# A change to a kernel

A Trainium2 kernel in Tile. Each change is traced through the code before it is run; then its result is given, and at the end why.

## The kernel

This version passes the check below. Lines that stand in the diff are not repeated here, as marked.

~~~python
import math
from contextlib import ExitStack
import concourse.bass as bass
import concourse.tile as tile
from concourse import mybir
from concourse.masks import make_identity
from concourse._compat import with_exitstack
F32 = mybir.dt.float32
AF = mybir.ActivationFunctionType
ALU = mybir.AluOpType
AX = mybir.AxisListType
P = 128
LN_EPS = 1e-05
DEN_EPS = 1e-06
GATE_MIN = 0.25
def bcast(ap, n):
    shape = list(ap.shape)
    return ap.unsqueeze(len(shape)).to_broadcast(shape + [n])
@with_exitstack
def kernel_body(
    ctx: ExitStack,
    tc: tile.TileContext,
    query: bass.AP,
    wqk: bass.AP,
    wv: bass.AP,
    wo: bass.AP,
    router_w: bass.AP,
    router_b: bass.AP,
    w1: bass.AP,
    w3: bass.AP,
    w2: bass.AP,
    c0: bass.AP,
    wmod0: bass.AP,
    wqkvw: bass.AP,
    wout: bass.AP,
    Wr: bass.AP,
    br: bass.AP,
    W1: bass.AP,
    W2: bass.AP,
    c1: bass.AP,
    wmod1: bass.AP,
    out: bass.AP,
):
    nc = tc.nc
    B, S, D = query.shape
    E0, _, F = w1.shape
    E1 = W1.shape[0]
    H = wqk.shape[1] // 2
    DH = wv.shape[1] // H
    KD = D // P
    NT = S // P
    NF = F // P
    HB = B // 2
    NG = 4
    GW = D // NG
    HD = 4
    NH1 = D // NG // HD
    RB = S // NH1
# ... lines 59 to 67 stand in the diff
        return psum.tile([P, D], F32, tag="o", name=name, bufs=2)
    def ps_m(shape, name):
        return psum.tile(shape, F32, tag="m", name=name, bufs=2)
    x = [xpool.tile([P, NT, D], F32, tag=f"x{b}", name=f"x{b}") for b in range(B)]
    nc.sync.dma_start(x[0], query[0].rearrange("(t p) d -> p t d", p=P))
    ident = const.tile([P, P], F32, name="ident")
    make_identity(nc, ident)
    ones = const.tile([P, P], F32, name="ones")
    nc.gpsimd.memset(ones, 1.0)
    tri = const.tile([P, P], F32, name="tri")
    nc.gpsimd.affine_select(
# ... lines 79 to 95 stand in the diff
    nc.sync.dma_start(Wr_sb, Wr.rearrange("(k p) e -> p k e", p=P))
    rb_sb = const.tile([P, E0], F32, name="rb_sb")
# ... lines 98 to 105 stand in the diff
            nc.sync.dma_start(cT, c.rearrange("(k p) b -> p k b", p=P))
            wm = mp.tile([P, KD, 6 * D], F32, tag="wm", name=f"wm{l}")
# ... lines 108 to 209 stand in the diff
        wv_sb = ap.tile([P, KD, H * DH], F32, tag="wv", name="wv_sb", bufs=1)
        nc.sync.dma_start(wv_sb, wv.rearrange("(k p) n -> p k n", p=P))
        NJ = H * DH // P
        wo_sb = ap.tile([P, NJ, D], F32, tag="wo", name="wo_sb", bufs=1)
        nc.sync.dma_start(wo_sb, wo.rearrange("(j p) d -> p j d", p=P))
        for b in range(1, B):
            nc.sync.dma_start(x[b], query[b].rearrange("(t p) d -> p t d", p=P))
# ... lines 217 to 224 stand in the diff
                    nc.tensor.matmul(
                        pq[:, t, :], hT[:, k, t * P : (t + 1) * P], wqk_sb[:, k, :],
                        start=(k == 0), stop=(k == KD - 1),
                    )
            th = ap.tile([P, NT, 2 * H], F32, tag="th", name=f"th{b}")
            nc.scalar.activation(th, pq, AF.Tanh)
            cs = ap.tile([P, NT, 2, 2 * H], F32, tag="cs", name=f"cs{b}")
            nc.scalar.activation(cs[:, :, 0, :], th, AF.Sin, bias=halfpi, scale=math.pi / 4)
            nc.scalar.activation(cs[:, :, 1, :], th, AF.Sin, scale=math.pi / 4)
            pd = ps_m([P, NT, 2, H], f"pd{b}")
            for t in range(NT):
                for u in range(t + 1):
                    nc.tensor.matmul(
                        pd[:, t], tri if u == t else ones, cs[:, u, :, H:],
                        start=(u == 0), stop=(u == t),
                    )
            ab = ap.tile([P, NT, 2, H], F32, tag="ab", name=f"ab{b}")
            rd = ap.tile([P, NT, H], F32, tag="rd", name=f"rd{b}")
            for i in range(2):
                nc.vector.tensor_mul(ab[:, :, i, :], cs[:, :, i, :H], pd[:, :, i, :])
            nc.vector.tensor_add(rd, ab[:, :, 0, :], ab[:, :, 1, :])
            nc.vector.tensor_scalar(rd, rd, DEN_EPS, None, ALU.add)
            nc.vector.reciprocal(rd, rd)
            for i in range(2):
                nc.vector.tensor_mul(ab[:, :, i, :], cs[:, :, i, :H], rd)
            carry = {}
            for t in range(NT):
                hdT = ap.tile([P, NJ, P], F32, tag="hdT", name=f"hdT{b}_{t}")
                for g in range(H // HG):
                    pv = ps_h(f"pv{b}_{t}_{g}")
                    for k in range(KD):
                        nc.tensor.matmul(
                            pv, hT[:, k, t * P : (t + 1) * P], wv_sb[:, k, g * 512 : (g + 1) * 512],
                            start=(k == 0), stop=(k == KD - 1),
                        )
                    kv = ap.tile([P, 2, HG, DH], F32, tag="kv", name=f"kv{b}_{t}_{g}", bufs=5)
                    for i in range(2):
                        nc.vector.tensor_mul(
                            kv[:, i],
                            pv.rearrange("p (h e) -> p h e", h=HG),
                            bcast(cs[:, t, i, H + g * HG : H + (g + 1) * HG], DH),
                        )
                    hd = []
                    for i in range(2):
                        pc = ps_h(f"pc{b}_{t}_{g}_{i}")
                        if t > 0:
                            nc.tensor.matmul(
                                pc, ones, carry[g][:, i].rearrange("p h e -> p (h e)"),
                                start=True, stop=False,
                            )
                        nc.tensor.matmul(
                            pc, tri, kv[:, i].rearrange("p h e -> p (h e)"),
                            start=(t == 0), stop=True,
                        )
                        hi = ap.tile([P, HG, DH], F32, tag=f"hd{i}", name=f"hd{b}_{t}_{g}_{i}")
                        nc.vector.tensor_mul(
                            hi,
                            pc.rearrange("p (h e) -> p h e", h=HG),
                            bcast(ab[:, t, i, g * HG : (g + 1) * HG], DH),
                        )
                        hd.append(hi)
                    if t == 0:
                        carry[g] = kv
                    elif t < NT - 1:
                        sums = ap.tile([P, 2, HG, DH], F32, tag="sums", name=f"sums{b}_{t}_{g}", bufs=4)
                        nc.gpsimd.tensor_tensor(sums, carry[g], kv, ALU.add)
                        carry[g] = sums
                    nc.vector.tensor_add(hd[0], hd[0], hd[1])
                    heads = hd[0].rearrange("p h e -> p (h e)")
                    pt = ps_m([P, 4, P], f"pht{b}_{t}_{g}")
                    for j in range(4):
                        nc.tensor.transpose(pt[:, j, :], heads[:, j * P : (j + 1) * P], ident)
                    nc.scalar.copy(hdT[:, 4 * g : 4 * g + 4, :], pt)
                po = ps_o(f"poa{b}_{t}")
                for j in range(NJ):
                    nc.tensor.matmul(
                        po, hdT[:, j, :], wo_sb[:, j, :], start=(j == 0), stop=(j == NJ - 1),
# ... lines 302 to 409 stand in the diff
        wq_sb.rearrange("p k i w c -> p k (i w c)"), wqkvw.rearrange("(k p) n -> p k n", p=P)
    )
    wout_sb = ap1.tile([P, KD, D], F32, tag="wout", name="wout_sb", bufs=1)
    nc.sync.dma_start(wout_sb, wout.rearrange("(k p) d -> p k d", p=P))
    GH = NH1 // 2
# ... lines 415 to 423 stand in the diff
            for gh in range(2):
                nm = f"{half}_{i}_{gh}"
                q = ap1.tile([P, NH1, NG * CW], F32, tag="q", name=f"q{nm}")
                for hb in range(NH1 // 4):
                    pq = ps_m([P, 4, NG, CW], f"pqk{nm}_{hb}")
                    for hh in range(4):
                        h = hb * 4 + hh
                        for k in range(KD):
                            nc.tensor.matmul(
                                pq[:, hh],
                                hT[:, k, h].rearrange("p b r -> p (b r)"),
                                wq_sb[:, k, i, :, gh * CW : (gh + 1) * CW],
                                start=(k == 0),
                                stop=(k == KD - 1),
                            )
                    nc.scalar.copy(
                        q[:, hb * 4 : hb * 4 + 4, :], pq.rearrange("p h w c -> p h (w c)")
                    )
                qv = q.rearrange("p h (w g d) -> p w d g h", w=NG, d=HD)
                full = [P, GC, NH1, NH1]
                for gc in range(GH // GC):
                    gs = slice(gc * GC, (gc + 1) * GC)
                    nm2 = f"{nm}_{gc}"
                    s = ap1.tile(full, F32, tag="s", name=f"s{nm2}")
                    for d in range(HD):
                        dst = s
                        if d:
                            dst = ap1.tile(full, F32, tag="pr", name=f"pr{nm2}_{d}")
                        nc.vector.tensor_tensor(
                            dst,
                            bcast(qv[:, 0, d, gs, :], NH1),
                            qv[:, 1, d, gs, :].unsqueeze(2).to_broadcast(full),
                            ALU.mult,
                        )
                        yield
                        if d:
                            nc.vector.tensor_add(s, s, dst)
                            yield
                    m = ap1.tile([P, GC, NH1], F32, tag="mx", name=f"mx{nm2}")
                    nc.vector.tensor_reduce(m, s, AX.X, ALU.max)
                    yield
                    nc.vector.tensor_tensor(s, s, bcast(m, NH1), ALU.subtract)
                    yield
                    nc.scalar.activation(s, s, AF.Exp, scale=HD ** -0.5)
                    nc.vector.tensor_reduce(m, s, AX.X, ALU.add)
                    nc.vector.reciprocal(m, m)
                    yield
                    g0 = gh * GH + gc * GC
                    oc = o[:, :, g0 * HD : (g0 + GC) * HD]
                    ov = oc.rearrange("p h (g d) -> p g d h", d=HD)
                    for d in range(HD):
                        pr = ap1.tile(full, F32, tag="pr", name=f"pv{nm2}_{d}")
                        nc.vector.tensor_tensor(
                            pr, s, qv[:, 2, d, gs, :].unsqueeze(2).to_broadcast(full), ALU.mult
                        )
                        yield
                        nc.vector.tensor_reduce(ov[:, :, d, :], pr, AX.X, ALU.add)
                        yield
                    o4 = oc.rearrange("p h (g d) -> p h g d", d=HD)
                    nc.vector.tensor_tensor(o4, o4, bcast(m.rearrange("p g h -> p h g"), HD), ALU.mult)
                    w0 = 3 * CW + gc * GC * HD
                    nc.vector.tensor_mul(oc, oc, q[:, :, w0 : w0 + GC * HD])
                    yield
            owT = ap1.tile([P, KD, HB, NH1, RQ], F32, tag="owT", name=f"owT{half}_{i}", bufs=4)
            for hb in range(NH1 // 4):
                pt = ps_m([GW, 4, P], f"pot{half}_{i}_{hb}")
                for hh in range(4):
                    nc.tensor.transpose(pt[:, hh, :], o[:, hb * 4 + hh, :], ident)
                pv = pt.rearrange("c h (b r u) -> c u b h r", b=HB, u=NG)
                for u in range(NG):
                    nc.scalar.copy(
                        owT[(u % 2) * GW : (u % 2 + 1) * GW, u // 2, :, hb * 4 : hb * 4 + 4, :],
                        pv[:, u],
                    )
                yield
            owTs.append(owT)
# ... lines 500 to 506 stand in the diff
                    nc.tensor.matmul(
                        po, owTs[i][:, k, t].rearrange("p h r -> p (h r)"), wout_sb[:, k, :],
# ... lines 509 to 533 stand in the diff
    import concourse.tile as _tile
    from concourse import mybir as _mybir
    from concourse.bass_utils import run_bass_kernel_spmd as _run
    a = {k: _np.asarray(v) for k, v in inputs.items()}
    H, D, DH = a["L0_attn_W_V"].shape
    ins = {
        "query": a["L0_attn_query"],
        "wqk": _np.concatenate([a["L0_attn_W_Q"][:, :, 0].T, a["L0_attn_W_K"][:, :, 0].T], axis=1),
        "wv": a["L0_attn_W_V"].transpose(1, 0, 2).reshape(D, H * DH),
        "wo": a["L0_attn_W_O"].transpose(2, 1, 0).reshape(H * DH, D),
        "router_w": a["L0_ffn_router_w"],
        "router_b": a["L0_ffn_router_b"],
        "w1": a["L0_ffn_w1"],
        "w3": a["L0_ffn_w3"],
        "w2": a["L0_ffn_w2"],
        "c0": a["L0_c"].T,
        "wmod0": a["L0_wmod"],
        "wqkvw": a["L1_attn_w_qkvw"],
        "wout": a["L1_attn_w_out"],
        "Wr": a["L1_ffn_Wr"],
        "br": a["L1_ffn_br"],
        "W1": a["L1_ffn_W1"],
        "W2": a["L1_ffn_W2"],
        "c1": a["L1_c"].T,
        "wmod1": a["L1_wmod"],
    }
    nc = _bacc.Bacc("TRN2", target_bir_lowering=False, num_devices=1)
    arrays, args = {}, []
    for name, v in ins.items():
        v = _np.ascontiguousarray(v)
        arrays[f"in_{name}_dram"] = v
        args.append(
            nc.dram_tensor(f"in_{name}_dram", v.shape, _mybir.dt.from_np(v.dtype), kind="ExternalInput").ap()
        )
    shape = a["L0_attn_query"].shape
    args.append(nc.dram_tensor("out_0_dram", shape, F32, kind="ExternalOutput").ap())
    with _tile.TileContext(nc) as tc:
        kernel_body(tc, *args)
    r = _run(nc, [arrays], core_ids=[0])
    return r.results[0]["out_0_dram"]
~~~

## The check

Each version is built for the chip and then run in the instruction-level simulator with its race detector on. The run must end, and the outputs must be finite and agree with the reference within bounds. A version can fail by a data race, a semaphore race, a deadlock, NaN or inf, wrong values, a read of memory that it has not written, or a refusal by the build. The simulator fills memory that was never written with NaN and refuses most reads of bytes that still belong to an earlier tile. Tile gives a tile its slot at its first write; tiles of one tag take their slots in the order in which the code first writes them, while other ready work may be reordered; a deadlock over slots is found when the kernel is built.

## Change 1, to the kernel above

~~~diff
--- before.py
+++ after.py
@@ -59,9 +59,10 @@
     RQ = RB // NG
     const = ctx.enter_context(tc.tile_pool(name="const", bufs=1))
     xpool = ctx.enter_context(tc.tile_pool(name="x", bufs=1))
-    wpool = ctx.enter_context(tc.tile_pool(name="w", bufs=4))
+    wpool = ctx.enter_context(tc.tile_pool(name="w", bufs=5))
     wk = ctx.enter_context(tc.tile_pool(name="wk", bufs=2))
     psum = ctx.enter_context(tc.tile_pool(name="psum", bufs=2, space=bass.MemoryType.PSUM))
+    dram = ctx.enter_context(tc.tile_pool(name="dram", bufs=1, space=bass.MemoryType.DRAM))
     def ps_h(name):
         return psum.tile([P, 512], F32, tag="h", name=name, bufs=4)
     def ps_o(name):
@@ -79,17 +80,25 @@
         out=tri, in_=ones, pattern=[[1, P]], compare_op=ALU.is_ge, fill=0.0,
         base=0, channel_multiplier=-1,
     )
-    sel = const.tile([B, B, P], F32, name="sel")
-    nc.gpsimd.memset(sel, 1.0)
-    nc.gpsimd.affine_select(
-        out=sel, in_=sel, pattern=[[-1, B], [0, P]], compare_op=ALU.is_equal, fill=0.0,
-        base=0, channel_multiplier=1,
-    )
     halfpi = const.tile([P, 1], F32, name="halfpi")
     nc.gpsimd.memset(halfpi, math.pi / 2)
     desc = const.tile([P, E1], F32, name="desc")
     for e in range(E1):
         nc.gpsimd.memset(desc[:, e : e + 1], float(E1 - e))
+    low = const.tile([P, E1, E1], F32, name="low")
+    nc.gpsimd.memset(low, 1.0)
+    nc.gpsimd.affine_select(
+        out=low, in_=low, pattern=[[1, E1], [-1, E1]], compare_op=ALU.is_ge, fill=0.0,
+        base=0, channel_multiplier=0,
+    )
+    TH = HB * NT
+    JMAX = 2 * TH + E0 - 1
+    iota_i = const.tile([P, JMAX], mybir.dt.int32, name="iota_i")
+    nc.gpsimd.iota(iota_i, pattern=[[1, JMAX]], base=0, channel_multiplier=0)
+    iota = const.tile([P, JMAX], F32, name="iota")
+    nc.vector.tensor_copy(iota, iota_i)
+    thr = const.tile([P, TH], F32, name="thr")
+    nc.vector.tensor_scalar(thr, iota[:, :TH], float(P), None, ALU.mult)
     rw_sb = const.tile([P, KD, E0], F32, name="rw_sb")
     nc.sync.dma_start(rw_sb, router_w.rearrange("(k p) e -> p k e", p=P))
     Wr_sb = const.tile([P, KD, E1], F32, name="Wr_sb")
@@ -98,8 +107,7 @@
     nc.sync.dma_start(rb_sb, router_b.partition_broadcast(P))
     br_sb = const.tile([P, E1], F32, name="br_sb")
     nc.sync.dma_start(br_sb, br.partition_broadcast(P))
-    modT = []
-    grow = const.tile([B, 4, D], F32, name="grow")
+    modT, mrows = [], []
     with tc.tile_pool(name="mod", bufs=2) as mp:
         for l, (c, wmod) in enumerate(((c0, wmod0), (c1, wmod1))):
             cT = mp.tile([P, KD, B], F32, tag="cT", name=f"cT{l}")
@@ -108,102 +116,78 @@
             nc.sync.dma_start(wm, wmod.rearrange("(k p) n -> p k n", p=P))
             sc = mp.tile([P, KD, B], F32, tag="sc", name=f"sc{l}")
             nc.scalar.activation(sc, cT, AF.Silu)
-            pm = ps_m([P, 4, KD, B], f"pmod{l}")
-            for j, col in enumerate((0, 1, 3, 4)):
-                for k in range(KD):
-                    for kk in range(KD):
-                        nc.tensor.matmul(
-                            pm[:, j, k, :],
-                            wm[:, kk, col * D + k * P : col * D + (k + 1) * P],
-                            sc[:, kk, :],
-                            start=(kk == 0),
-                            stop=(kk == KD - 1),
-                        )
-            mt = const.tile([P, 4, KD, B], F32, name=f"modT{l}")
-            nc.vector.tensor_copy(mt, pm)
-            for j in (1, 3):
-                nc.vector.tensor_scalar(mt[:, j], mt[:, j], 1.0, None, ALU.add)
-            modT.append(mt)
-            pg = ps_h(f"pgate{l}")
-            for g, col in enumerate((2, 5)):
+            rows = mp.tile([B, 6, D], F32, tag="rows", name=f"rows{l}")
+            flat = rows.rearrange("b c d -> b (c d)")
+            for n in range(3):
+                pr = ps_h(f"pmod{l}_{n}")
                 for kk in range(KD):
                     nc.tensor.matmul(
-                        pg[:B, g * D : (g + 1) * D],
-                        sc[:, kk, :],
-                        wm[:, kk, col * D : (col + 1) * D],
-                        start=(kk == 0),
-                        stop=(kk == KD - 1),
-                    )
-            sgn = mp.tile([B, 2 * D], F32, tag="sgn", name=f"sgn{l}")
-            nc.vector.tensor_scalar(sgn, pg[:B, :], 0.0, 2.0, ALU.is_ge, ALU.mult)
-            mag = mp.tile([B, 2 * D], F32, tag="mag", name=f"mag{l}")
-            nc.scalar.activation(mag, pg[:B, :], AF.Abs)
-            nc.vector.tensor_scalar(mag, mag, GATE_MIN, None, ALU.max)
-            nc.vector.scalar_tensor_tensor(
-                grow[:, 2 * l : 2 * l + 2, :].rearrange("b g d -> b (g d)"),
-                sgn, -1.0, mag, ALU.add, ALU.mult,
-            )
-    def gate_rows(j, b):
-        pg = ps_m([P, D], f"pgr{j}_{b}")
-        nc.tensor.matmul(pg, sel[:, b, :], grow[:, j, :], start=True, stop=True)
-        g = wk.tile([P, D], F32, tag="gate", name=f"gate{j}_{b}", bufs=5)
-        nc.scalar.copy(g, pg)
+                        pr[:B, :], sc[:, kk, :], wm[:, kk, n * 512 : (n + 1) * 512],
+                        start=(kk == 0), stop=(kk == KD - 1),
+                    )
+                nc.vector.tensor_copy(flat[:, n * 512 : (n + 1) * 512], pr[:B, :])
+            for j in (1, 4):
+                nc.vector.tensor_scalar(rows[:, j], rows[:, j], 1.0, None, ALU.add)
+            for j in (2, 5):
+                sgn = mp.tile([B, D], F32, tag="sgn", name=f"sgn{l}_{j}")
+                nc.vector.tensor_scalar(sgn, rows[:, j], 0.0, 2.0, ALU.is_ge, ALU.mult)
+                mag = mp.tile([B, D], F32, tag="mag", name=f"mag{l}_{j}")
+                nc.scalar.activation(mag, rows[:, j], AF.Abs)
+                nc.vector.tensor_scalar(mag, mag, GATE_MIN, None, ALU.max)
+                nc.vector.scalar_tensor_tensor(rows[:, j], sgn, -1.0, mag, ALU.add, ALU.mult)
+            md = dram.tile([B, 6, D], F32, name=f"md{l}")
+            nc.sync.dma_start(md, rows)
+            mrows.append(md)
+            pm = ps_m([P, 2, KD, B], f"pmT{l}")
+            for j in range(2):
+                for k in range(KD):
+                    nc.tensor.transpose(pm[:, j, k, :], rows[:, j, k * P : (k + 1) * P], ident[:B, :B])
+            mt = const.tile([P, 2, KD, B], F32, name=f"modT{l}")
+            nc.vector.tensor_copy(mt, pm)
+            modT.append(mt)
+    def mod_rows(l, j, n, b, name):
+        g = wk.tile([P, n, D], F32, tag=f"rows{n}", name=f"{name}{l}_{b}", bufs=5 if n == 1 else 2)
+        nc.sync.dma_start(g, mrows[l][b, j : j + n, :].partition_broadcast(P))
         return g
-    def norm_T(l, j, b, dst):
-        st = wk.tile([P, NT, 6], F32, tag="st", name=f"st{l}_{j}_{b}")
-        mv = wk.tile([P, NT, 2], F32, tag="mv", name=f"mv{l}_{j}_{b}")
+    def stats(b, nm):
+        st = wk.tile([P, NT, 6], F32, tag="st", name=f"st{nm}")
+        mv = wk.tile([P, NT, 2], F32, tag="mv", name=f"mv{nm}")
         for t in range(NT):
             nc.vector.bn_stats(st[:, t, :], x[b][:, t, :])
             nc.vector.bn_aggr(mv[:, t, :], st[:, t, :])
-        v = wk.tile([P, NT], F32, tag="var", name=f"var{l}_{j}_{b}")
+        v = wk.tile([P, NT], F32, tag="var", name=f"var{nm}")
         nc.vector.tensor_scalar(v, mv[:, :, 1], LN_EPS, None, ALU.add)
-        r = wk.tile([P, NT], F32, tag="rstd", name=f"rstd{l}_{j}_{b}")
+        r = wk.tile([P, NT], F32, tag="rstd", name=f"rstd{nm}")
         nc.scalar.activation(r, v, AF.Sqrt)
         nc.vector.reciprocal(r, r)
-        n = wk.tile([P, NT], F32, tag="newton", name=f"newton{l}_{j}_{b}")
+        n = wk.tile([P, NT], F32, tag="newton", name=f"newton{nm}")
         nc.vector.scalar_tensor_tensor(n, r, -0.5, r, ALU.mult, ALU.mult)
         nc.vector.tensor_mul(n, n, v)
         nc.vector.scalar_tensor_tensor(r, n, 1.5, r, ALU.add, ALU.mult)
-        xn = wk.tile([P, NT, D], F32, tag="xn", name=f"xn{l}_{j}_{b}", bufs=1)
+        return mv, r
+    def norm_T(l, b, dst):
+        mv, r = stats(b, f"{l}_{b}")
+        xn = wk.tile([P, NT, D], F32, tag="xn", name=f"xn{l}_{b}", bufs=1)
         for t in range(NT):
             nc.vector.tensor_scalar(
                 xn[:, t, :], x[b][:, t, :], mv[:, t, 0:1], r[:, t : t + 1],
                 ALU.subtract, ALU.mult,
             )
         for k in range(KD):
-            pt = ps_m([P, NT, P], f"pt{l}_{j}_{b}_{k}")
+            pt = ps_m([P, NT, P], f"pt{l}_{b}_{k}")
             for t in range(NT):
                 nc.tensor.transpose(pt[:, t, :], xn[:, t, k * P : (k + 1) * P], ident)
             flat = pt.rearrange("p t q -> p (t q)")
             if len(dst.shape) == 4:
                 flat = flat.rearrange("p (h r) -> p h r", h=dst.shape[2])
             nc.scalar.activation(
-                dst[:, k],
-                flat,
-                AF.Identity,
-                bias=modT[l][:, 2 * j, k, b : b + 1],
-                scale=modT[l][:, 2 * j + 1, k, b : b + 1],
+                dst[:, k], flat, AF.Identity,
+                bias=modT[l][:, 0, k, b : b + 1], scale=modT[l][:, 1, k, b : b + 1],
             )
-    def residual(po, gate, b, t, name, scale=None):
-        tmp = wk.tile([P, D], F32, tag="tmp", name=name, bufs=4)
-        if scale is None:
-            nc.vector.tensor_mul(tmp, po, gate)
-        else:
-            nc.vector.scalar_tensor_tensor(tmp, po, scale, gate, ALU.mult, ALU.mult)
+    def residual(po, gate, b, t, name):
+        tmp = wk.tile([P, D], F32, tag="tmp", name=name, bufs=2)
+        nc.vector.tensor_mul(tmp, po, gate)
         nc.gpsimd.tensor_tensor(x[b][:, t, :], x[b][:, t, :], tmp, ALU.add)
-    def load_expert(l, e):
-        parts = ((w1, "k"), (w3, "k"), (w2, "f")) if l == 0 else ((W1, "k"), (W2, "f"))
-        tiles = []
-        for n, (src, kind) in enumerate(parts):
-            wt = wpool.tile([P, KD * F], F32, tag="w", name=f"w{l}_{e}_{n}")
-            if kind == "k":
-                view = wt.rearrange("p (k f) -> p k f", k=KD)
-                nc.sync.dma_start(view, src[e].rearrange("(k p) f -> p k f", p=P))
-            else:
-                view = wt.rearrange("p (f d) -> p f d", f=NF)
-                nc.sync.dma_start(view, src[e].rearrange("(f p) d -> p f d", p=P))
-            tiles.append(view)
-        return tiles
     with tc.tile_pool(name="at0", bufs=2) as ap:
         wqk_sb = ap.tile([P, KD, 2 * H], F32, tag="wqk", name="wqk_sb", bufs=1)
         nc.sync.dma_start(wqk_sb, wqk.rearrange("(k p) n -> p k n", p=P))
@@ -217,8 +201,8 @@
         HG = 512 // DH
         for b in range(B):
             hT = ap.tile([P, KD, S], F32, tag="hT0", name=f"hT0_{b}")
-            norm_T(0, 0, b, hT)
-            ga = gate_rows(0, b)
+            norm_T(0, b, hT)
+            ga = mod_rows(0, 2, 1, b, "ga")[:, 0]
             pq = ps_m([P, NT, 2 * H], f"pq{b}")
             for t in range(NT):
                 for k in range(KD):
@@ -302,108 +286,230 @@
                     )
                 residual(po, ga, b, t, f"ra{b}_{t}")
     fp = ctx.enter_context(tc.tile_pool(name="ffn", bufs=2))
-    def first_max(v, E, name):
-        m = wk.tile([P, NT], F32, tag="rm", name=f"m{name}", bufs=4)
+    SYNC = mybir.DependencyInfo(mybir.DependencyClass.Sync, mybir.DependencyReason.DATA)
+    SPE = mybir.EngineType.SP
+    PAD = TH // 2
+    def first_max(v, E, m, o, name):
         nc.vector.tensor_reduce(m, v, AX.X, ALU.max)
-        o = wk.tile([P, NT, E], F32, tag="ro", name=f"o{name}", bufs=4)
         nc.vector.tensor_tensor(o, v, bcast(m, E), ALU.is_equal)
         nc.vector.tensor_mul(o, o, desc[:, :E].unsqueeze(1).to_broadcast([P, NT, E]))
         k = wk.tile([P, NT], F32, tag="rm", name=f"k{name}", bufs=4)
         nc.vector.tensor_reduce(k, o, AX.X, ALU.max)
         nc.vector.tensor_tensor(o, o, bcast(k, E), ALU.is_equal)
-        return o, m
-    def route(l, i, b, hT):
-        E = E0 if l == 0 else E1
-        r_sb, b_sb = (rw_sb, rb_sb) if l == 0 else (Wr_sb, br_sb)
-        pl = ps_m([P, NT, E], f"pl{l}_{b}")
-        for t in range(NT):
-            for k in range(KD):
-                nc.tensor.matmul(
-                    pl[:, t, :], hT[:, k, i, t * P : (t + 1) * P], r_sb[:, k, :],
-                    start=(k == 0), stop=(k == KD - 1),
-                )
-        z = wk.tile([P, NT, E], F32, tag="z", name=f"z{l}_{b}")
-        nc.vector.tensor_tensor(z, pl, b_sb.unsqueeze(1).to_broadcast([P, NT, E]), ALU.add)
-        gt = fp.tile([P, NT, E], F32, tag="gt", name=f"gt{l}_{b}", bufs=5)
-        if l == 0:
-            s = wk.tile([P, NT], F32, tag="rs", name=f"s{b}")
-            nc.vector.tensor_reduce(s, z, AX.X, ALU.max)
-            nc.vector.tensor_tensor(z, z, bcast(s, E), ALU.subtract)
-            nc.scalar.activation(z, z, AF.Exp)
-            nc.vector.tensor_reduce(s, z, AX.X, ALU.add)
-            nc.vector.reciprocal(s, s)
-            nc.vector.tensor_mul(z, z, bcast(s, E))
-            o1, _ = first_max(z, E, f"a{b}")
-            z2 = wk.tile([P, NT, E], F32, tag="z2", name=f"z2_{b}")
-            nc.vector.scalar_tensor_tensor(z2, o1, -2.0, z, ALU.mult, ALU.add)
-            o2, _ = first_max(z2, E, f"b{b}")
-            nc.vector.tensor_add(o1, o1, o2)
-            nc.vector.tensor_mul(z, z, o1)
-            nc.vector.tensor_reduce(s, z, AX.X, ALU.add)
-            nc.vector.reciprocal(s, s)
-            nc.vector.tensor_mul(gt, z, bcast(s, E))
-        else:
-            nc.scalar.activation(z, z, AF.Exp, scale=-1.0)
-            nc.vector.tensor_scalar(z, z, 1.0, None, ALU.add)
-            nc.vector.reciprocal(z, z)
-            o, m = first_max(z, E, f"c{b}")
-            nc.vector.tensor_mul(gt, o, bcast(m, E))
-        return gt
-    loaded = {}
-    def ffn(l, batches, order, nxt, pump):
-        hT = fp.tile([P, KD, HB, S], F32, tag="hT", name=f"hTf{l}_{batches[0]}")
-        gates, gts = [], []
-        for i, b in enumerate(batches):
-            norm_T(l, 1, b, hT[:, :, i, :])
-            gates.append(gate_rows(2 * l + 1, b))
-            gts.append(route(l, i, b, hT))
-        for n, e in enumerate(order):
-            if (l, e) not in loaded:
-                loaded[l, e] = load_expert(l, e)
-            ws = loaded.pop((l, e))
-            for i, b in enumerate(batches):
-                if i == 1:
-                    after = (l, order[n + 1]) if n + 1 < len(order) else nxt
-                    if after == (l, e):
-                        loaded[after] = ws
-                    elif after is not None:
-                        loaded[after] = load_expert(*after)
-                gT = []
-                for f in range(NF):
-                    fs = slice(f * P, (f + 1) * P)
-                    p1 = ps_h(f"p1_{l}_{e}_{b}_{f}")
+    class Moe:
+        def __init__(self, l, batches):
+            self.l, self.batches = l, batches
+            self.nm = nm = f"{l}_{batches[0]}"
+            self.E = E0 if l == 0 else E1
+            self.C = 2 if l == 0 else 1
+            self.J = self.C * TH + self.E - 1
+            self.hs = dram.tile([self.J * P, D], F32, name=f"hs{nm}")
+            self.ys = dram.tile([self.J * P, D], F32, name=f"ys{nm}")
+        def route(self):
+            l, E, C, nm = self.l, self.E, self.C, self.nm
+            r_sb, b_sb = (rw_sb, rb_sb) if l == 0 else (Wr_sb, br_sb)
+            ht = fp.tile([P, TH, D], F32, tag="ht", name=f"ht{nm}", bufs=1)
+            acc = [
+                fp.tile([P, PAD + TH, E], F32, tag=f"acc{i}", name=f"acc{i}_{nm}", bufs=1)
+                for i in range(3)
+            ]
+            for a in acc:
+                nc.gpsimd.memset(a[:, :PAD, :], 0.0)
+            ch = [fp.tile([P, TH, E], F32, tag=f"ch{i}", name=f"ch{i}_{nm}", bufs=1) for i in range(C)]
+            self.gp = [fp.tile([P, TH], F32, tag=f"gp{i}", name=f"gp{i}_{nm}", bufs=2) for i in range(C)]
+            for i, b in enumerate(self.batches):
+                bm = f"{l}_{b}"
+                ts_ = slice(i * NT, (i + 1) * NT)
+                ss = mod_rows(l, 3, 2, b, "ss")
+                mv, r = stats(b, f"f{bm}")
+                for t in range(NT):
+                    h = ht[:, i * NT + t, :]
+                    nc.vector.scalar_tensor_tensor(
+                        h, x[b][:, t, :], mv[:, t, 0:1], ss[:, 1], ALU.subtract, ALU.mult
+                    )
+                    nc.vector.scalar_tensor_tensor(h, h, r[:, t : t + 1], ss[:, 0], ALU.mult, ALU.add)
+                yield
+                hT = fp.tile([P, KD, S], F32, tag="hTr", name=f"hTr{bm}", bufs=1)
+                for k in range(KD):
+                    pt = ps_m([P, NT, P], f"ptr{bm}_{k}")
+                    for t in range(NT):
+                        nc.tensor.transpose(pt[:, t, :], ht[:, i * NT + t, k * P : (k + 1) * P], ident)
+                    nc.scalar.copy(hT[:, k], pt.rearrange("p t q -> p (t q)"))
+                pl = ps_m([P, NT, E], f"pl{bm}")
+                for t in range(NT):
                     for k in range(KD):
                         nc.tensor.matmul(
-                            p1, ws[0][:, k, fs], hT[:, k, i, :], start=(k == 0), stop=(k == KD - 1)
-                        )
-                    g = fp.tile([P, S], F32, tag="gT", name=f"gT{l}_{e}_{b}_{f}", bufs=12)
-                    if l == 0:
-                        p3 = ps_h(f"p3_{l}_{e}_{b}_{f}")
+                            pl[:, t, :], hT[:, k, t * P : (t + 1) * P], r_sb[:, k, :],
+                            start=(k == 0), stop=(k == KD - 1),
+                        )
+                yield
+                z = wk.tile([P, NT, E], F32, tag="z", name=f"z{bm}")
+                nc.vector.tensor_tensor(z, pl, b_sb.unsqueeze(1).to_broadcast([P, NT, E]), ALU.add)
+                now = acc[0][:, PAD + i * NT : PAD + (i + 1) * NT, :]
+                m = [g[:, ts_] for g in self.gp]
+                o = [c_[:, ts_, :] for c_ in ch]
+                if l == 0:
+                    s = wk.tile([P, NT], F32, tag="rs", name=f"s{b}")
+                    nc.vector.tensor_reduce(s, z, AX.X, ALU.max)
+                    nc.vector.tensor_tensor(z, z, bcast(s, E), ALU.subtract)
+                    nc.scalar.activation(z, z, AF.Exp)
+                    nc.vector.tensor_reduce(s, z, AX.X, ALU.add)
+                    nc.vector.reciprocal(s, s)
+                    nc.vector.tensor_mul(z, z, bcast(s, E))
+                    first_max(z, E, m[0], o[0], f"a{b}")
+                    nc.vector.scalar_tensor_tensor(z, o[0], -2.0, z, ALU.mult, ALU.add)
+                    first_max(z, E, m[1], o[1], f"b{b}")
+                    nc.vector.tensor_add(now, o[0], o[1])
+                    nc.vector.tensor_add(s, m[0], m[1])
+                    nc.vector.reciprocal(s, s)
+                    for q in m:
+                        nc.vector.tensor_mul(q, q, s)
+                else:
+                    nc.scalar.activation(z, z, AF.Exp, scale=-1.0)
+                    nc.vector.tensor_scalar(z, z, 1.0, None, ALU.add)
+                    nc.vector.reciprocal(z, z)
+                    first_max(z, E, m[0], o[0], f"c{b}")
+                    nc.vector.tensor_copy(now, o[0])
+                yield
+            src, dst, other = acc
+            for n in range(TH.bit_length() - 1):
+                sh = 1 << n
+                nc.vector.tensor_add(
+                    dst[:, PAD:, :], src[:, PAD:, :], src[:, PAD - sh : PAD - sh + TH, :]
+                )
+                src, dst, other = (dst, other, src) if n == 0 else (dst, src, other)
+            pre = src[:, PAD - 1 : PAD - 1 + TH, :]
+            pk = ps_m([P, TH, E], f"pk{nm}")
+            nc.tensor.matmul(pk, tri, acc[0][:, PAD:, :], start=True, stop=False)
+            nc.tensor.matmul(pk, ones, pre, start=False, stop=True)
+            pn = ps_m([P, E], f"pn{nm}")
+            nc.tensor.matmul(pn, ones, src[:, PAD + TH - 1, :], start=True, stop=True)
+            cmp_ = wk.tile([P, E, TH], F32, tag="cmp", name=f"cmp{nm}", bufs=1)
+            nc.vector.tensor_tensor(
+                cmp_, bcast(pn, TH), thr.unsqueeze(1).to_broadcast([P, E, TH]), ALU.is_gt
+            )
+            nt = wk.tile([P, E], F32, tag="nt", name=f"nt{nm}")
+            nc.vector.tensor_reduce(nt, cmp_, AX.X, ALU.add)
+            upto = wk.tile([P, E, E], F32, tag="upto", name=f"upto{nm}", bufs=1)
+            nc.vector.tensor_tensor(
+                upto, low[:, :E, :E], nt.unsqueeze(1).to_broadcast([P, E, E]), ALU.mult
+            )
+            end = wk.tile([P, E], F32, tag="end", name=f"end{nm}")
+            nc.vector.tensor_reduce(end, upto, AX.X, ALU.add)
+            base = wk.tile([P, E], F32, tag="base", name=f"base{nm}")
+            nc.vector.tensor_sub(base, end, nt)
+            nc.vector.tensor_scalar(base, base, float(P), -1.0, ALU.mult, ALU.add)
+            rank = fp.tile([P, TH, E], F32, tag="rank", name=f"rank{nm}", bufs=1)
+            nc.vector.tensor_tensor(rank, pk, base.unsqueeze(1).to_broadcast([P, TH, E]), ALU.add)
+            self.pos = []
+            for i in range(C):
+                nc.vector.tensor_mul(ch[i], ch[i], rank)
+                p_ = fp.tile([P, TH], mybir.dt.int32, tag=f"pos{i}", name=f"pos{i}_{nm}", bufs=2)
+                with nc.allow_low_precision("whole numbers"):
+                    nc.vector.tensor_reduce(p_, ch[i], AX.X, ALU.add)
+                self.pos.append(p_)
+            J = self.J
+            past = wk.tile([1, J, E], F32, tag="past", name=f"past{nm}", bufs=1)
+            nc.vector.tensor_tensor(
+                past, bcast(iota[0:1, :J], E), end[0:1].unsqueeze(1).to_broadcast([1, J, E]), ALU.is_ge
+            )
+            which = wk.tile([1, J], F32, tag="which", name=f"which{nm}", bufs=1)
+            nc.vector.tensor_reduce(which, past, AX.X, ALU.add)
+            self.which = fp.tile([1, J], mybir.dt.int32, tag="whichi", name=f"whichi{nm}", bufs=2)
+            nc.vector.tensor_scalar(self.which, which, float(E - 1), None, ALU.min)
+            yield
+            self.scattered = []
+            for t in range(TH):
+                for i in range(C):
+                    ins = nc.gpsimd.indirect_dma_start(
+                        out=self.hs,
+                        out_offset=bass.IndirectOffsetOnAxis(ap=self.pos[i][:, t : t + 1], axis=0),
+                        in_=ht[:, t, :],
+                        in_offset=None,
+                    ).ins
+                    tc.declare_no_dep(ins, group=f"sc{nm}", reason="each row has its own slot")
+                    tc.add_to_no_dep_group(f"sc{nm}", ins)
+                    self.scattered.append(ins)
+                if t % 4 == 3:
+                    yield
+        def tile(self, j):
+            l, nm = self.l, f"{self.nm}_{j}"
+            e = nc.values_load(
+                self.which[0:1, j : j + 1], engines=[SPE], min_val=0, max_val=self.E - 1,
+                skip_runtime_bounds_check_because="a count of at most E, cut to E - 1",
+            )
+            ws = []
+            for n, (src, kind) in enumerate(
+                ((w1, "k"), (w3, "k"), (w2, "f")) if l == 0 else ((W1, "k"), (W2, "f"))
+            ):
+                wt = wpool.tile([P, KD * F], F32, tag="w", name=f"w{nm}_{n}")
+                m = KD if kind == "k" else NF
+                view = wt.rearrange("p (m f) -> p m f", m=m)
+                nc.sync.dma_start(
+                    view, src[bass.ds(e, 1)].rearrange("o (m p) f -> p (o m) f", p=P)
+                )
+                ws.append(view)
+            xs = fp.tile([P, D], F32, tag="xs", name=f"xs{nm}", bufs=3)
+            ld = nc.sync.dma_start(xs, self.hs[j * P : (j + 1) * P, :]).ins
+            for s in self.scattered:
+                tc.add_manual_dep(ld, s.name, SYNC, reason="rows of the slots")
+            pt = ps_m([P, KD, P], f"pxs{nm}")
+            for k in range(KD):
+                nc.tensor.transpose(pt[:, k, :], xs[:, k * P : (k + 1) * P], ident)
+            xT = fp.tile([P, KD, P], F32, tag="xT", name=f"xT{nm}", bufs=3)
+            nc.scalar.copy(xT, pt)
+            g = fp.tile([P, NF, P], F32, tag="g", name=f"g{nm}", bufs=2)
+            for q in range(NF // 4):
+                gq = g[:, 4 * q : 4 * q + 4, :].rearrange("p f t -> p (f t)")
+                pp = []
+                for n in range(len(ws) - 1):
+                    p1 = ps_h(f"p{n}_{nm}_{q}")
+                    for f4 in range(4):
+                        f = 4 * q + f4
                         for k in range(KD):
                             nc.tensor.matmul(
-                                p3, ws[1][:, k, fs], hT[:, k, i, :], start=(k == 0), stop=(k == KD - 1)
+                                p1[:, f4 * P : (f4 + 1) * P], ws[n][:, k, f * P : (f + 1) * P], xT[:, k, :],
+                                start=(k == 0), stop=(k == KD - 1),
                             )
-                        nc.scalar.activation(g, p1, AF.Silu)
-                        nc.vector.tensor_mul(g, g, p3)
-                    else:
-                        nc.scalar.activation(g, p1, AF.Gelu)
-                    gT.append(g)
-                    pump()
+                    pp.append(p1)
+                nc.scalar.activation(gq, pp[0], AF.Silu if l == 0 else AF.Gelu)
+                if l == 0:
+                    nc.vector.tensor_mul(gq, gq, pp[1])
+            po = ps_o(f"po{nm}")
+            for f in range(NF):
+                nc.tensor.matmul(po, g[:, f, :], ws[-1][:, f, :], start=(f == 0), stop=(f == NF - 1))
+            y = fp.tile([P, D], F32, tag="y", name=f"y{nm}", bufs=3)
+            nc.scalar.copy(y, po)
+            nc.sync.dma_start(self.ys[j * P : (j + 1) * P, :], y)
+        def combine(self):
+            l = self.l
+            for i, b in enumerate(self.batches):
+                gb = mod_rows(l, 5, 1, b, "gb")[:, 0]
                 for t in range(NT):
-                    po = ps_o(f"po{l}_{e}_{b}_{t}")
-                    for f in range(NF):
-                        nc.tensor.matmul(
-                            po, gT[f][:, t * P : (t + 1) * P], ws[-1][:, f, :],
-                            start=(f == 0), stop=(f == NF - 1),
-                        )
-                    residual(po, gates[i], b, t, f"rf{l}_{e}_{b}_{t}", gts[i][:, t, e : e + 1])
-                if l == 1 and n == len(order) - 1:
+                    tt = i * NT + t
+                    for c in range(self.C):
+                        yg = fp.tile([P, D], F32, tag="yg", name=f"yg{l}_{b}_{t}_{c}", bufs=4)
+                        nc.gpsimd.indirect_dma_start(
+                            out=yg,
+                            out_offset=None,
+                            in_=self.ys,
+                            in_offset=bass.IndirectOffsetOnAxis(ap=self.pos[c][:, tt : tt + 1], axis=0),
+                        )
+                        nc.vector.scalar_tensor_tensor(
+                            yg, yg, self.gp[c][:, tt : tt + 1], gb, ALU.mult, ALU.mult
+                        )
+                        nc.gpsimd.tensor_tensor(x[b][:, t, :], x[b][:, t, :], yg, ALU.add)
+                if l == 1:
                     nc.sync.dma_start(out[b].rearrange("(t p) d -> p t d", p=P), x[b])
+        def run(self, steps, n):
+            for j in range(self.J):
+                self.tile(j)
+                for _ in range(n):
+                    next(steps, None)
+            for _ in steps:
+                pass
     first, second = list(range(HB)), list(range(HB, B))
     even, odd = list(range(0, B, 2)), list(range(1, B, 2))
-    fwd0, fwd1 = list(range(E0)), list(range(E1))
-    loaded[0, 0] = load_expert(0, 0)
-    ffn(0, first, fwd0, (0, E0 - 1), lambda: None)
     ap1 = ctx.enter_context(tc.tile_pool(name="at1", bufs=2))
     wq_sb = ap1.tile([P, KD, NG, NG, GW], F32, tag="wq", name="wq_sb", bufs=1)
     nc.sync.dma_start(
@@ -415,9 +521,9 @@
     GC = 2
     CW = GH * HD
     def attend(half, owTs):
-        hT = fp.tile([P, KD, NH1, HB, RB], F32, tag="hT", name=f"hTa{half}")
+        hT = ap1.tile([P, KD, NH1, HB, RB], F32, tag="hTa", name=f"hTa{half}", bufs=1)
         for i in range(HB):
-            norm_T(1, 0, half * HB + i, hT[:, :, :, i, :])
+            norm_T(1, half * HB + i, hT[:, :, :, i, :])
             yield
         for i in range(NG):
             o = ap1.tile([P, NH1, GW], F32, tag="o", name=f"o{half}_{i}", bufs=1)
@@ -500,7 +606,7 @@
     def attend_out(half, owTs):
         for i in range(NG):
             b = 2 * i + half
-            ga = gate_rows(2, b)
+            ga = mod_rows(1, 2, 1, b, "ga")[:, 0]
             for t in range(HB):
                 po = ps_o(f"pao{b}_{t}")
                 for k in range(KD):
@@ -509,25 +615,25 @@
                         start=(k == 0), stop=(k == KD - 1),
                     )
                 residual(po, ga, b, t, f"rao{b}_{t}")
-    def pumped(steps, n):
-        def pump():
-            for _ in range(n):
-                next(steps, None)
-        return pump
+    m0, m1 = Moe(0, first), Moe(0, second)
+    for _ in m0.route():
+        pass
+    m0.run(m1.route(), 1)
+    m0.combine()
     owA, owB = [], []
-    steps = attend(0, owA)
-    ffn(0, second, fwd0[::-1], (1, 0), pumped(steps, 7))
-    for _ in steps:
+    m1.run(attend(0, owA), 20)
+    m1.combine()
+    m2, m3 = Moe(1, even), Moe(1, odd)
+    attend_out(0, owA)
+    for _ in m2.route():
         pass
-    steps = attend(1, owB)
-    for _ in range(HB):
-        next(steps)
-    attend_out(0, owA)
-    ffn(1, even, fwd1, (1, E1 - 1), pumped(steps, 4))
-    for _ in steps:
+    m2.run(attend(1, owB), 30)
+    m2.combine()
+    attend_out(1, owB)
+    for _ in m3.route():
         pass
-    attend_out(1, owB)
-    ffn(1, odd, fwd1[::-1], None, lambda: None)
+    m3.run(iter(()), 0)
+    m3.combine()
 def kernel(**inputs):
     import numpy as _np
     import concourse.bacc as _bacc
~~~

### Trace

1. The diff, hunk by hunk.
 - Pools: `w` goes from 4 to 5 buffers, and a DRAM pool `dram` is added.
 - Constants: `sel` goes; `low`, `iota_i`, `iota` and `thr` come.
 - Modulation: it is computed as rows `[B, 6, D]`, sent to DRAM tiles `md{l}`, and read back by `mod_rows`. `modT` keeps two columns.
 - `norm_T` is split into `stats` and the normalisation. `residual` loses `scale`.
 - The dense `ffn` becomes `Moe`: `route` sorts tokens into slots of DRAM `hs`, `tile` runs one expert on 128 slots, and `combine` gathers from `ys`.
 - `attend` takes its `hT` from `ap1`, tag `hTa`. `attend_out` uses `mod_rows`.
 - The tail is rewritten. `pumped` and the early `next(steps)` loop go.

2. Sizes. `n * 512` over three parts covers `6 * D`, so D=256 and KD=2. `b = 2 * i + half` with `NG = 4` gives B=8, HB=4. The order loops and PSUM tiles `[P, NT, P]` of at most one bank fit S=512, NT=4. Then TH=16, PAD=8, and J = 32+E0-1 for layer 0, 16+E1-1 for layer 1.

3. Are the modulation rows complete before use? Parts n=0, 1, 2 write columns 0–511, 512–1023 and 1024–1535 of `flat`, which is all of `rows`. Rows 1 and 4 gain 1.0; rows 2 and 5 become sign times max(|g|, 0.25). `nc.sync.dma_start(md, rows)` follows and `mod_rows` reads the tracked tile `md`. Transposing `rows[:, j, k*P...]` with `ident[:B, :B]` contracts 8 partitions and yields `[128, 8]`, matching `pm[:, j, k, :]`. Indices 0 and 1 are shift and scale, matching `norm_T`.

4. The running sum over TH. At n=0, acc1 is formed from acc0 with shift 1; the tuple then makes src=acc1, dst=acc2. n=1 writes acc2 with shift 2, n=2 writes acc1 with shift 4, n=3 writes acc2 with shift 8. The farthest read starts at `PAD - 8 = 0`, in the zeros set by `memset(a[:, :PAD, :], 0.0)`. acc0 is intact for `pk`. `pre` starts at index 7, a zero, so it is an exclusive sum. With `tri` giving p<=q, the rank is inclusive.

5. Slot positions. `thr` holds 0, 128, ..., 1920, so `nt` is ceil(count/128). `low` keeps i-j>=0, so `end` is an inclusive sum, and `base` is (end-nt)*128-1. An expert's first token gets inclusive rank 1 and hence its first slot. The total of tiles is at most C*16+E-1, so positions fit in J*128 rows. `pn` and `pk` are each the only PSUM tensor in their VectorE instruction, as the Trainium skill's PSUM page requires.

6. The scatter dependencies. Each scatter joins `declare_no_dep` with its group, and its rows are distinct by step 5. Could a load of `hs` overtake it? `tc.add_manual_dep(ld, s.name, SYNC, ...)` links every load to every scatter, with Sync class. `ht` has one buffer, so the next `route` writing it waits for the scatters that read it.

7. Who writes each row of `hs`? Only the scatter does: TH*C transfers of 128 rows, so 4096 rows in layer 0 and 2048 in layer 1. `hs` has J*P rows: 4096+(E0-1)*128, or 2048+(E1-1)*128. Hence exactly (E-1)*128 rows have no writer, whatever the routing. No memset or fill of `hs` is printed in the constructor or in `route`.

8. Who reads them? `run` does `for j in range(self.J): self.tile(j)`, and `tile` issues `nc.sync.dma_start(xs, self.hs[j * P : (j + 1) * P, :])` with all 128 rows. So all J*P rows are read, including the unwritten ones. Clamping `which` to E-1 picks legal weights for surplus tiles but does not skip their load. For E>1 the read of never-written DRAM happens in `m0.run`, by its last trips at the latest.

9. Do the unwritten rows stay harmless? With NaN fill, the load into `xs` reads NaN on the padding rows. `nc.tensor.transpose(pt[:, k, :], xs..., ident)` is, per the Trainium skill's TensorE page, a matmul with identity in transpose mode; if treated as sums, NaN times 0 would spread to every slot of that tile. As a pure move it would remain in padding columns, then in rows of `y` that no `self.pos` names. Either way never-written bytes are consumed.

10. `combine`: the gather reads `self.ys`, a tracked tile, after all J stores; every row of `ys` is stored. The positions are held in two buffers per tag, m0/m1 then m2/m3, and m2 is routed after `m0.combine()`. No slot cycle appears.

11. The tail. Before, `steps = attend(1, owB)` was advanced HB times before `attend_out(0, owA)`. Those four steps were `norm_T` on batches 4 to 7. Now `attend_out(0, owA)` comes first, and `attend(1, owB)` starts inside `m2.run`. Does `attend_out(0)` touch those batches? With `b = 2 * i + half` it adds to x[0], x[2], x[4], x[6]. Thus `norm_T(1, 1 * HB + i, ...)` reads x[4] and x[6] with the attention residual already added. Tile preserves this program order, so layer 1 attention for the second half has wrong inputs. The gates are at least 0.25 in magnitude, so the shift is unlikely to be small. This is a second, certain value fault.

12. Space cannot be totalled, since F, E0 and omitted tiles are unknown; the added constants are small. `JMAX` covers layer 1 if E1 <= 16+E0, which the printed lines leave open.

13. Weighing. Two faults stand on every schedule: `hs` rows loaded without a writer, met in the first layer's `m0.run`, and the reordered normalisation, met only in output values. The earlier is the read of unwritten DRAM. It might surface as NaN, or, if confined and tolerated, give way to the wrong values of step 11. The forecast is failure, first by reading memory never written.

Verdict before the run: it reads memory that it has not written, or goes out of bounds (chance of passing: 5 in 100).

### Result

The version produced NaN or inf.

~~~text
NonfiniteError: hs0_0_2737 has 24832 nan elements, 75.78125%
~~~

## Trying a fix

Steps 7 and 8 found it: `hs0_0` is the layer-0 `hs`; 24832 NaN elements are 97 unwritten rows of one 128-row load (75.78125%). A repair must fill `hs` before the scatters, since routing picks the gaps. Step 11's normalisation order is mended too.

~~~diff
--- before.py
+++ after.py
@@ -309,4 +309,9 @@
             l, E, C, nm = self.l, self.E, self.C, self.nm
             r_sb, b_sb = (rw_sb, rb_sb) if l == 0 else (Wr_sb, br_sb)
+            zero = fp.tile([P, D], F32, tag="yg", name=f"zero{nm}", bufs=4)
+            nc.gpsimd.memset(zero, 0.0)
+            fills = [
+                nc.sync.dma_start(self.hs[j * P : (j + 1) * P, :], zero).ins for j in range(self.J)
+            ]
             ht = fp.tile([P, TH, D], F32, tag="ht", name=f"ht{nm}", bufs=1)
             acc = [
@@ -430,4 +435,6 @@
                     tc.declare_no_dep(ins, group=f"sc{nm}", reason="each row has its own slot")
                     tc.add_to_no_dep_group(f"sc{nm}", ins)
+                    for fill in fills:
+                        tc.add_manual_dep(ins, fill.name, SYNC, reason="zeros before the rows")
                     self.scattered.append(ins)
                 if t % 4 == 3:
@@ -625,8 +632,11 @@
     m1.combine()
     m2, m3 = Moe(1, even), Moe(1, odd)
+    steps = attend(1, owB)
+    for _ in range(HB):
+        next(steps)
     attend_out(0, owA)
     for _ in m2.route():
         pass
-    m2.run(attend(1, owB), 30)
+    m2.run(steps, 30)
     m2.combine()
     attend_out(1, owB)
~~~

Every row of `hs` now holds zero or a token, and each scatter waits for all the fills, so no load meets NaN. Batches 4 to 7 are normalised before `attend_out(0, owA)`. The zero tile shares tag `yg`, so it adds no space. The risks are the many extra dependency edges, ordering around the no-dependency group, and a further value fault behind the NaN. A pass is more likely than not. Chance of passing: 77 in 100.

The patched version passed the check.

The pass confirms the patched version as a whole; no run tested the fill or the reordered normalisation alone, and it was not run on a chip. The fill cures the undefined padding, and waiting for all fills is not excess, because slots are known only at run time. The patch also moves the start of `attend(1, owB)`, its `HB` normalisations, out of `m2.run`. The try's "must" is too strong: a fill of every row has to come before the scatters, but a repair that writes only the rows left over by the routing could come later.

## Why change 1 failed

By the stated check, memory never written is NaN, so a buffer loaded whole needs a writer for every row. The dense `ffn` had no slots or padding. The early `next(steps)` calls in the old tail kept the second rule: normalise before an addition changes the input.

Chip harm is not settled: unselected columns stay apart in the expert matmuls, but the Trainium skill's TensorE page gives the transpose as `in.T @ identity`, where a NaN might reach other columns.

The trace in hindsight. The forecast of failure and its cause were right, though the check reported NaN rather than the class named in the verdict, a read of unwritten memory. Steps 7 and 8 decided it and hold. Step 13's doubt whether the read "might surface as NaN" is settled: it did. Step 9's doubt about spreading through the transpose stays open, since the message names `hs` itself. Step 11's second fault follows from the code: x[4] and x[6] are altered before they are normalised. Step 12 is wrong to count omitted tiles among the unknowns: every line marked as left out stands in the diff. The values of `F` and `E0` are indeed not printed.

To carry over. When a dense loop becomes sorting into padded slots, count the rows that the scatter writes against the rows that later loads read, and find what defines the padding before the first whole-tile load.
